# A change to a kernel

A Trainium2 kernel in raw Bass. Each change is traced through the code before it is run; then its result is given, and at the end why.

## The inputs

The reference program's inputs, by name, type and shape:

~~~text
x: float32 [64, 32, 512]
itok_B_8_3872: int32 [64]
L0_cond_log_dt: float32 [32]
L0_cond_C: float32 [32, 64, 2]
L0_cond_log_A_real: float32 [32, 64]
L0_cond_A_imag: float32 [32, 64]
L0_cond_D: float32 [32]
L0_ffn_w_gate: float32 [1376, 512]
L0_ffn_w_up: float32 [1376, 512]
L0_ffn_w_down: float32 [512, 1376]
L0_ffn_s_gate: float32 [1]
L0_ffn_s_up: float32 [1]
L0_ffn_s_down: float32 [1]
~~~

## The kernel

This version passes the check below. Parts that the changes do not touch are left out, as marked.

~~~python
from contextlib import ExitStack
import concourse.bass as bass
from concourse import mybir
P = 128
ALU = mybir.AluOpType
ACT = mybir.ActivationFunctionType
AX = mybir.AxisListType
BF16 = mybir.dt.bfloat16
F32 = mybir.dt.float32
I32 = mybir.dt.int32
ROUND = 1.5 * 2.0 ** 23
EPS = 1e-5
SQRT7 = 7.0 ** 0.5
LOG2E = 1.4426950408889634
LN2_HI, LN2_LO = 0.693145751953125, 1.42860677e-06
TWO_PI = (6.28125, 0.0019352436065673828, 6.3618434e-08)
HALF_PI = 1.5707963267948966
def adaln_ffn(nc, x, length, log_dt, C, log_A_real, A_imag, Dskip,
              w_gate, w_up, w_down, s_gate, s_up, s_down, out):
    B, H, L = x.shape
    N = log_A_real.shape[1]
    I = w_gate.shape[0]
    assert B * 2 == P and L == 4 * P and N * 2 == P and w_gate.shape[1] == L
    T = B * H // P
    KB = L // P
    IB = -(-I // P)
    IR = I - (IB - 1) * P
    HG = H // 2
    JB = 32
    JA = L // JB
    CH = [(0, 464), (464, 464), (928, I - 928)]
    NC = len(CH)
    SPLIT = 6
    IT_SPLIT = 6
    k_back = nc.dram_tensor("k_back", [H, L + P], F32, kind="Internal")
    with ExitStack() as ctx:
        def sb(name, shape, dt=F32):
            return ctx.enter_context(nc.sbuf_tensor(name, shape, dt))
        def psum(name):
            return ctx.enter_context(nc.psum_tensor(name, [P, 512], F32))
        def sem(name):
            return ctx.enter_context(nc.semaphore(name))
        gate_ps = [psum("gate_ps0"), psum("gate_ps1")]
        up_ps = [psum("up_ps0"), psum("up_ps1")]
        tr_act_ps = psum("tr_act_ps")
        tr_dve_ps = psum("tr_dve_ps")
        conv_ps = psum("conv_ps")
        down_ps = psum("down_ps")
        wt_ps = [up_ps[0], up_ps[1], gate_ps[0], gate_ps[1]]
        ident = sb("ident", [P, P])
        ident_bf = sb("ident_bf", [P, P], BF16)
        averaging = sb("averaging", [P, P])
        zeros = sb("zeros", [HG, P])
        round_col = sb("round_col", [P, 1])
        unround_col = sb("unround_col", [P, 1])
# ... lines 56 to 58 left out
        ldt_in = sb("ldt_in", [HG, 2])
# ... lines 60 to 79 left out
        f = sb("f", [P, 2, 2 * HG, JB + 1])
        ka = sb("ka", [P, 2, HG, JA])
        kb1 = sb("kb1", [P, HG, JB])
        d_sel = sb("d_sel", [P, JA])
        d_row = sb("d_row", [P, HG, JB])
        d_in = sb("d_in", [P, HG])
        k_sb = [sb(f"k_sb{g}", [JA, HG, JB]) for g in range(2)]
        raw = [sb("raw_gate", [P, IB, L]), sb("raw_up", [P, IB, L]), sb("raw_down", [P, KB, I])]
        tern = [sb("tern_gate", [P, IB, L], BF16), sb("tern_up", [P, IB, L], BF16),
                sb("tern_down", [P, KB, I], BF16)]
        gate_t = sb("gate_t", [P, KB, I], BF16)
        up_t = sb("up_t", [P, KB, I], BF16)
        down_t = sb("down_t", [P, IB, L], BF16)
# ... lines 93 to 95 left out
        scl = sb("scl", [P, 3])
        wscale = sb("wscale", [P, 3])
        wscale_dn = sb("wscale_dn", [P, 1])
        len_i = sb("len_i", [P, 1], I32)
        lens = sb("lens", [P, 1])
# ... lines 101 to 126 left out
        par_loaded = sem("par_loaded")
        rest_loaded = sem("rest_loaded")
        w_loaded = [[sem(f"w_loaded{m}{i}") for i in range(2)] for m in range(3)]
        x_loaded = [sem(f"x_loaded{p}") for p in range(2)]
        res_loaded = [sem(f"res_loaded{p}") for p in range(2)]
        toep_loaded = [sem(f"toep_loaded{p}") for p in range(2)]
        stored = [sem(f"stored{p}") for p in range(2)]
        k_stored = [sem(f"k_stored{g}") for g in range(2)]
        pool_step = sem("pool_step")
        cs_inputs = sem("cs_inputs")
        cs_ready = sem("cs_ready")
        pool_consts = sem("pool_consts")
        dve_consts = sem("dve_consts")
        dve_step = sem("dve_step")
        zeros_ready = sem("zeros_ready")
        par_packed = sem("par_packed")
        ident_ready = sem("ident_ready")
        par_turned = sem("par_turned")
        par_copied = sem("par_copied")
        tables_ready = sem("tables_ready")
        k_summed = sem("k_summed")
        k_ready = [sem(f"k_ready{g}") for g in range(2)]
        w_summed = sem("w_summed")
        w_mean_ps = sem("w_mean_ps")
        winv_ready = sem("winv_ready")
        w_rounded = sem("w_rounded")
        w_tern = [sem(f"w_tern{m}") for m in range(3)]
        w_turned = sem("w_turned")
        w_copied = sem("w_copied")
# ... lines 156 to 176 left out
        def wait(eng, s, v):
            if not isinstance(v, int) or v > 0:
                eng.wait_ge(s, v)
        def weight_part(m, i):
            n, first = (KB, KB // 2) if m == 2 else (IB, SPLIT)
            return slice(0, first) if i == 0 else slice(first, n)
        def rows(t, tile, half):
            return t[:, bass.ds(2 * tile + half, 1), :].rearrange("b h s -> b (h s)")
        FIRST, LOOP0, LOOP1, LAST = -2, 2, T - 2, T
        def iterations(eng, body, last=LAST):
            for m in range(0, LOOP0):
                body(m, m // 2, m % 2, m)
            with eng.Fori(LOOP0 // 2, LOOP1 // 2) as i:
                for p in range(2):
                    body(2 * i + p, i, p, None)
            for m in range(LOOP1, last + 1):
                body(m, m // 2, m % 2, m)
        PAR_LOADS, REST_LOADS = 5, 7
        block = ctx.enter_context(nc.Block())
        @block.sync
        def _(sp):
            for dst, src in (
                (par_in[:, 0], log_A_real.rearrange("(g h) n -> h g n", g=2)),
                (par_in[:, 1], A_imag.rearrange("(g h) n -> h g n", g=2)),
                (ldt_in[:, 0:1], log_dt[0:HG].rearrange("(h a) -> h a", a=1)),
                (ldt_in[:, 1:2], log_dt[HG:H].rearrange("(h a) -> h a", a=1)),
                (c_in[:].rearrange("h g n c -> h g (n c)"), C.rearrange("(g h) n c -> h g (n c)", g=2)),
            ):
                sp.dma_start(dst, src).then_inc(par_loaded, 16)
            def load_x(tile, j, p):
                for half in range(2):
                    sp.dma_start(x_in[p][half * B:(half + 1) * B, :], rows(x, tile, half)).then_inc(x_loaded[p], 16)
            for dst, src in (
                (d_in[0:1], Dskip[0:HG].rearrange("(a h) -> a h", a=1)),
                (d_in[N:N + 1], Dskip[HG:H].rearrange("(a h) -> a h", a=1)),
                (len_i[0:B], length.rearrange("(b a) -> b a", a=1)),
                (len_i[B:P], length.rearrange("(b a) -> b a", a=1)),
                (scl[:, 0:1], bass.AP(s_gate.tensor, 0, [[0, P], [1, 1]])),
                (scl[:, 1:2], bass.AP(s_up.tensor, 0, [[0, P], [1, 1]])),
                (scl[:, 2:3], bass.AP(s_down.tensor, 0, [[0, P], [1, 1]])),
            ):
                sp.dma_start(dst, src).then_inc(rest_loaded, 16)
            load_x(0, 0, 0)
            load_x(1, 0, 1)
            sp.wait_ge(zeros_ready, 1)
            for g in range(2):
                heads = k_back.ap()[g * HG:(g + 1) * HG]
                sp.dma_start(heads[:, L:L + P], zeros[:]).then_inc(k_stored[g], 16)
            def load_toep(tile, p):
                src = bass.AP(k_back, (2 * tile) * (L + P), [[1, P], [L + P, 2], [1, L]])
                sp.dma_start(toep[p][:], src).then_inc(toep_loaded[p], 16)
            def store_k(g):
                sp.wait_ge(k_ready[g], 1)
                dst = k_back.ap()[g * HG:(g + 1) * HG, 0:L].rearrange("h (a b) -> a h b", b=JB)
                sp.dma_start(dst, k_sb[g][:]).then_inc(k_stored[g], 16)
            store_k(0)
            sp.wait_ge(k_stored[0], 32)
            load_toep(0, 0)
            load_toep(1, 1)
            store_k(1)
            sp.wait_ge(k_stored[1], 32)
            def body(m, j, p, k):
                n = m + 2
                if k is None or k < T - 2:
                    sp.wait_ge(xt_turned, n - 1)
                    load_x(n, j + 1, p)
                    sp.wait_ge(conv_done, n - 1)
                    load_toep(n, p)
                if k is None or k >= 2:
                    sp.wait_ge(out_ready, m - 1)
                    for half in range(2):
                        sp.dma_start(rows(out, m - 2, half), o_sb[p][half * B:(half + 1) * B, :]).then_inc(stored[p], 16)
                if k is None or k < T:
                    for half in range(2):
                        sp.dma_start(x_res[p][half * B:(half + 1) * B, :], rows(x, m, half)).then_inc(res_loaded[p], 16)
            iterations(sp, body, T + 1)
            for p in range(2):
                sp.wait_ge(stored[p], 32 * (T // 2))
        @block.gpsimd
        def _(pool):
            nc.gpsimd.memset(ident[:], 0.0).then_inc(pool_consts, 1)
            nc.gpsimd.iota(steps_i, pattern=[[1, L]], base=0, channel_multiplier=0).then_inc(pool_consts, 1)
            pool.wait_ge(pool_consts, 1)
            nc.gpsimd.affine_select(out=ident[:], in_=ident[:], compare_op=ALU.not_equal, fill=1.0, base=0,
                                    pattern=[[-1, P]], channel_multiplier=1).then_inc(pool_consts, 1)
            def weight_round(m):
                pool.wait_ge(winv_ready, m + 1)
                for i in range(2):
                    s = weight_part(m, i)
                    nc.gpsimd.tensor_scalar(raw[m][:, s, :], raw[m][:, s, :], winv[:, m:m + 1], ROUND,
                                            ALU.mult, ALU.add).then_inc(w_rounded, 1)
            weight_round(0)
            steps_done = [0]
            def step(ins):
                ins.then_inc(pool_step, 1)
                steps_done[0] += 1
                pool.wait_ge(pool_step, steps_done[0])
            def both(a):
                return a.broadcast_to([P, 2, HG])
            tt = nc.gpsimd.tensor_tensor
            pool.wait_ge(cs_inputs, 1)
            w = f[:, :, 0:HG, 1]
            tt(c1[:], w, both(par[:, 2:3]), ALU.mult)
            step(tt(c2[:], w, both(par[:, 3:4]), ALU.mult))
            tt(cs[:, 0], c1[:, 0], c2[:, 1], ALU.subtract)
            step(tt(cs[:, 1], c1[:, 1], c2[:, 0], ALU.add))
            tt(c1[:], cs[:], both(avec[:, 0:1]), ALU.mult)
            step(tt(c2[:], cs[:], both(avec[:, 1:2]), ALU.mult))
            tt(cs[:, 0], c1[:, 0], c2[:, 1], ALU.add)
            step(tt(cs[:, 1], c1[:, 1], c2[:, 0], ALU.subtract))
            tt(cs[:], cs[:], both(inv_a2[:, 2:3]), ALU.mult).then_inc(cs_ready, 1)
            weight_round(1)
            weight_round(2)
        @block.tensor
        def _(pe):
# ... lines 292 to 297 left out
            def mean(m):
                pe.wait_ge(w_summed, 2 * (m + 1))
                wait(pe, winv_ready, m)
                for i in range(2):
                    mm = pe.matmul(down_ps[:, m:m + 1], averaging[:], wsum[:, m, i:i + 1],
                                   start=(i == 0), stop=(i == 1))
                mm.then_inc(w_mean_ps, 1)
            def xt(n, j, p):
                pe.wait_ge(x_loaded[p], 32 * (j + 1))
                wait(pe, xt_copied, n)
                wait(pe, it_act_copied, n - 2)
                for i in range(KB):
                    mm = pe.transpose(tr_act_ps[:, i * P:(i + 1) * P], x_in[p][:, i * P:(i + 1) * P], ident[:])
                mm.then_inc(xt_turned, 1)
            def conv(n, j, p):
                pe.wait_ge(xt_copied, n + 1)
                pe.wait_ge(toep_loaded[p], 16 * (j + 1))
                wait(pe, y_masked, n)
                for i in range(KB):
                    for half in range(2):
                        mm = pe.matmul(conv_ps[half * B:(half + 1) * B, 0:L - i * P],
                                       x_t[:, i, half * B:(half + 1) * B], toep[p][:, half, i * P:L],
                                       start=(i == 0), stop=(i == KB - 1))
                mm.then_inc(conv_done, 1)
            def qt(n):
                pe.wait_ge(y_quant, n + 1)
                wait(pe, q_copied, n)
                wait(pe, it_dve_copied, n - 1)
                for i in range(KB):
                    mm = pe.transpose(tr_dve_ps[:, i * P // 2:(i + 1) * P // 2].bitcast(BF16),
                                      y_q[:, i * P:(i + 1) * P], ident_bf[:])
                mm.then_inc(q_turned, 1)
            def turn_inner(m, g0):
                for g in range(-(-IB // 2)):
                    k = g0 + g
                    pe.wait_ge(w_tern[m], 1 if 2 * g + 2 <= SPLIT else 2)
                    if k == 2:
                        pe.wait_ge(k_ready[0], 1)
                        pe.wait_ge(k_ready[1], 1)
                    wait(pe, w_copied, k - 3)
                    bank = wt_ps[k % 4][:].bitcast(BF16).rearrange("p (k c) -> p k c", k=KB)
                    for c in range(2 * g, min(2 * g + 2, IB)):
                        r = P if c < IB - 1 else IR
                        o = (c - 2 * g) * P
                        for i in range(KB):
                            mm = pe.transpose(bank[:, i, o:o + r], tern[m][0:r, c, i * P:(i + 1) * P],
                                              ident_bf[0:r, 0:r])
                    mm.then_inc(w_turned, 1)
            def turn_down(g0):
                pe.wait_ge(relu_done, NC)
                pe.wait_ge(inter_ready, NC)
                for g in range(-(-IB // 2)):
                    k = g0 + g
                    pe.wait_ge(w_tern[2], 2)
                    wait(pe, w_copied, k - 3)
                    bank = wt_ps[k % 4][:].bitcast(BF16).rearrange("p (c o) -> p c o", c=2)
                    for c in range(2 * g, min(2 * g + 2, IB)):
                        r = P if c < IB - 1 else IR
                        for i in range(KB):
                            mm = pe.transpose(bank[0:r, c - 2 * g, i * P:(i + 1) * P],
                                              tern[2][:, i, c * P:c * P + r], ident_bf[:])
                    mm.then_inc(w_turned, 1)
            mean(0)
            pe.wait_ge(par_copied, 1)
            xt(0, 0, 0)
            mean(1)
            pe.wait_ge(tables_ready, 1)
            for g in range(2):
                one = slice(g * N, g * N + 1)
                pe.matmul(gate_ps[g][0:JA, :], d_sel[one, :], d_row[one].rearrange("p h b -> p (h b)"),
                          start=True, stop=False, skip_group_check=True)
                rows_g = slice(g * N, (g + 1) * N)
                for h in range(HG):
                    dst = gate_ps[g][0:JA, h * JB:(h + 1) * JB]
                    pe.matmul(dst, ka[rows_g, 0, h], kb1[rows_g, h], start=False, stop=False,
                              skip_group_check=True)
                    mm = pe.matmul(dst, ka[rows_g, 1, h], f[rows_g, 1, h, 0:JB], start=False,
                                   stop=(h == HG - 1), skip_group_check=True)
                mm.then_inc(k_summed, 1)
            pe.wait_ge(ident_ready, 1)
            turn_inner(0, 0)
            turn_inner(1, 6)
            conv(0, 0, 0)
            xt(1, 0, 1)
            qt(0)
            conv(1, 0, 1)
            pe.wait_ge(w_copied, 12)
            def products(m, p, c):
                c0, cn = CH[c]
                bank = (NC * p + c) % 2
                pe.wait_ge(q_copied, m + 1)
                wait(pe, relu_done, NC * m + c - 1)
                wait(pe, inter_ready, NC * m + c - 1)
                for i in range(KB):
                    pe.matmul(gate_ps[bank][:, 0:cn], q_t[p][:, i, :], gate_t[:, i, c0:c0 + cn],
                              start=(i == 0), stop=(i == KB - 1))
                    mm = pe.matmul(up_ps[bank][:, 0:cn], q_t[p][:, i, :], up_t[:, i, c0:c0 + cn],
                                   start=(i == 0), stop=(i == KB - 1))
                mm.then_inc(gu_done, 1)
            def turn_inter(m, k):
                pe.wait_ge(inter_quant, m)
                pe.wait_ge(xt_copied, m + 2 if k is None else min(k + 2, T))
                for c in range(IT_SPLIT):
                    mm = pe.transpose(tr_act_ps[:, c * P // 2:(c + 1) * P // 2].bitcast(BF16),
                                      inter_q[:, c * P:(c + 1) * P], ident_bf[:])
                mm.then_inc(it_turned, 1)
                pe.wait_ge(q_copied, m + 1 if k is None else min(k + 1, T))
                for c in range(IT_SPLIT, IB):
# ... lines 406 to 410 left out
            def down(m):
                pe.wait_ge(it_act_copied, m)
                wait(pe, out_ready, m - 1)
                for c in range(IB):
                    if c == IT_SPLIT:
                        pe.wait_ge(it_dve_copied, m)
                    r = P if c < IB - 1 else IR
                    mm = pe.matmul(down_ps[:], i_t[0:r, c, :], down_t[0:r, c, :],
                                   start=(c == 0), stop=(c == IB - 1))
                mm.then_inc(down_done, 1)
            def body(m, j, p, k):
                if k is None or k < T:
                    products(m, p, 0)
                if k is None or k >= 1:
                    turn_inter(m, k)
                if k is None or k < T:
                    products(m, p, 1)
                    products(m, p, 2)
                if k is None or k < T - 2:
                    xt(m + 2, j + 1, p)
                if k is None or k >= 1:
                    down(m)
                if k is None or k < T - 1:
                    qt(m + 1)
                if k is None or k < T - 2:
                    conv(m + 2, j + 1, p)
                if k is not None and k == 0:
                    mean(2)
                    turn_down(12)
                    pe.wait_ge(w_copied, 18)
            iterations(pe, body)
        @block.scalar
        def _(act):
            def part(tensors, m, i):
                return tensors[m][:, weight_part(m, i), :].rearrange("p c k -> p (c k)")
            def load_inner(m, w):
                full = w[0:(IB - 1) * P, :].rearrange("(c p) k -> p c k", p=P)
                act.dma_start(raw[m][:, 0:SPLIT, :], full[:, 0:SPLIT, :]).then_inc(w_loaded[m][0], 16)
                act.dma_start(raw[m][:, SPLIT:IB - 1, :], full[:, SPLIT:, :]).then_inc(w_loaded[m][1], 16)
                act.dma_start(raw[m][0:IR, IB - 1, :], w[(IB - 1) * P:I, :]).then_inc(w_loaded[m][1], 16)
            def weight_sum(m):
                for i in range(2):
                    act.wait_ge(w_loaded[m][i], 16 if m == 2 or i == 0 else 32)
                    src = part(raw, m, i)
                    nc.scalar.activation(part(tern, m, i), src, ACT.Abs,
                                         accum_out=wsum[:, m, i:i + 1]).then_inc(w_summed, 1)
            def weight_tern(m):
                for i in range(2):
                    act.wait_ge(w_rounded, 2 * m + i + 1)
                    nc.scalar.activation(part(tern, m, i), part(raw, m, i), ACT.Sign,
                                         bias=unround_col[:]).then_inc(w_tern[m], 1)
            def xt_copy(n):
                act.wait_ge(xt_turned, n + 1)
                nc.scalar.copy(x_t[:].rearrange("p k t -> p (k t)"), tr_act_ps[:]).then_inc(xt_copied, 1)
            def y_sum(n, p):
                act.wait_ge(y_masked, n + 1)
                nc.scalar.activation(y_r[:], y[:], ACT.Abs, accum_out=ysum[p][:]).then_inc(y_summed, 1)
            def y_round(n):
                act.wait_ge(yscale_ready, n + 1)
                nc.scalar.activation(y_r[:], y[:], ACT.Identity, bias=round_col[:],
                                     scale=yscale[:]).then_inc(y_rounded, 1)
            load_inner(0, w_gate)
            load_inner(1, w_up)
            down_rows = w_down.rearrange("(c p) i -> p c i", p=P)
            for i in range(2):
                s = weight_part(2, i)
                act.dma_start(raw[2][:, s, :], down_rows[:, s, :]).then_inc(w_loaded[2][i], 16)
            act.wait_ge(dve_consts, 1)
            weight_sum(0)
            xt_copy(0)
            weight_sum(1)
            weight_tern(0)
            weight_tern(1)
            xt_copy(1)
            weight_sum(2)
            y_sum(0, 0)
            y_round(0)
            def body(m, j, p, k):
                def relu_square(c):
                    cn = CH[c][1]
                    bank = (NC * p + c) % 2
                    act.wait_ge(gu_done, NC * m + c + 1)
                    wait(act, inter_ready, NC * m + c - 1)
                    nc.scalar.activation(g2[bank][:, 0:cn], gate_ps[bank][:, 0:cn], ACT.Relu,
                                         scale=gu_scale[p][:, 0:1]).then_inc(relu_done, 1)
                    act.wait_ge(relu_done, NC * m + c + 1)
                    nc.scalar.activation(g2[bank][:, 0:cn], g2[bank][:, 0:cn],
                                         ACT.Square).then_inc(g2_ready, 1)
                if k is None or k < T:
                    act.wait_ge(gu_scale_ready, m + 1)
                    relu_square(0)
                if k is None or k < T - 1:
                    y_sum(m + 1, 1 - p)
                if k is None or k >= 1:
                    act.wait_ge(it_turned, 2 * m - 1)
                    nc.scalar.copy(i_t[:, 0:IT_SPLIT, :].rearrange("p c t -> p (c t)"),
                                   tr_act_ps[:, 0:IT_SPLIT * P // 2].bitcast(BF16)).then_inc(it_act_copied, 1)
                if k is None or k < T:
                    relu_square(1)
                if k is None or k < T - 1:
                    y_round(m + 1)
                if k is None or k < T:
                    relu_square(2)
                if k is None or k < T - 2:
                    xt_copy(m + 2)
            iterations(act, body)
        @block.vector
        def _(dve):
            v = nc.vector
            count = [0]
            def mark(ins):
                ins.then_inc(dve_step, 1)
                count[0] += 1
                return count[0]
            def after(n):
                dve.wait_ge(dve_step, n)
            def step(ins):
                after(mark(ins))
# ... lines 529 to 549 left out
            FACT = [1.0]
# ... lines 551 to 656 left out
            v.scalar_tensor_tensor(out=f[:, 1, :, 1], in0=em[:], scalar=1.0, in1=tz[:, 1],
                                   op0=ALU.add, op1=ALU.mult).then_inc(cs_inputs, 1)
            dve.wait_ge(cs_inputs, 1)
            def double(k, n, heads):
                fr, fi = f[:, 0, 0:heads, 1:n + 1], f[:, 1, 0:heads, 1:n + 1]
                gr, gi = (f[:, c, 0:heads, k:k + 1].broadcast_to([P, heads, n]) for c in range(2))
# ... lines 663 to 668 left out
                n2 = mark(v.tensor_tensor(ts[0], ts[0], ts[1], ALU.subtract))
                v.tensor_tensor(f[:, 1, 0:heads, k + 1:k + n + 1], ts[2], ts[3], ALU.add)
                after(n2)
                step(v.tensor_tensor(f[:, 0, 0:heads, k + 1:k + n + 1], ts[0], fr, ALU.add))
            def weight_mean(m, step=step):
                dve.wait_ge(w_mean_ps, m + 1)
                v.tensor_tensor(wscale[:, m:m + 1], down_ps[:, m:m + 1], scl[:, m:m + 1], ALU.mult)
                step(v.tensor_scalar(weps[:, m:m + 1], down_ps[:, m:m + 1], EPS, None, ALU.add))
                v.reciprocal(winv[:, m:m + 1], weps[:, m:m + 1]).then_inc(winv_ready, 1)
            dve.wait_ge(rest_loaded, 16 * REST_LOADS)
            v.tensor_copy(lens[:], len_i[:])
            for g in range(2):
                v.tensor_copy(d_row[g * N:g * N + 1, :, 0], d_in[g * N:g * N + 1, :])
            weight_mean(0)
            k = 1
            while k < JB:
                double(k, k, 2 * HG if k < JA else HG)
                k *= 2
                if k == JA:
                    weight_mean(1)
            dve.wait_ge(cs_ready, 1)
            csr, csi = (cs[:, c].rearrange("p (h a) -> p h a", a=1).broadcast_to([P, HG, JA]) for c in range(2))
            ar, ai = f[:, 0, HG:2 * HG, 0:JA], f[:, 1, HG:2 * HG, 0:JA]
            ts = [t.rearrange("p (h a) -> p h a", h=HG) for t in pt]
            v.scalar_tensor_tensor(out=ts[0], in0=ar, scalar=1.0, in1=csr, op0=ALU.add, op1=ALU.mult)
            v.tensor_tensor(ts[1], ai, csi, ALU.mult)
            v.scalar_tensor_tensor(out=ts[2], in0=ar, scalar=1.0, in1=csi, op0=ALU.add, op1=ALU.mult)
            v.tensor_tensor(ts[3], ai, csr, ALU.mult)
            step(v.tensor_scalar(kb1[:], f[:, 0, 0:HG, 0:JB], 1.0, None, ALU.add))
            v.tensor_tensor(ka[:, 0, :, ::-1], ts[0], ts[1], ALU.subtract)
            v.scalar_tensor_tensor(out=ka[:, 1, :, ::-1], in0=ts[2], scalar=-1.0, in1=ts[3],
                                   op0=ALU.mult, op1=ALU.subtract).then_inc(tables_ready, 1)
            def weight_tern_down(i):
                dve.wait_ge(w_rounded, 4 + i + 1)
                s = weight_part(2, i)
                v.tensor_scalar(tern[2][:, s, :], raw[2][:, s, :], ROUND, -1.0,
                                ALU.subtract, ALU.max).then_inc(w_tern[2], 1)
            def weight_copy(m, g0):
                for g in range(-(-IB // 2)):
                    k = g0 + g
                    dve.wait_ge(w_turned, k + 1)
                    c = 2 * g
                    n = min(2 * P, I - c * P)
                    bank = wt_ps[k % 4][:].bitcast(BF16)
                    if m < 2:
                        dst = (gate_t, up_t)[m][:, :, c * P:c * P + n]
                        src = bank.rearrange("p (k c) -> p k c", k=KB)[:, :, 0:n]
                    elif c < IB - 1:
                        dst, src = down_t[:, c:c + 2, :], bank.rearrange("p (c o) -> p c o", c=2)
                    else:
                        dst, src = down_t[0:IR, c, :], bank[0:IR, 0:L]
                    if m < 2:
                        v.tensor_copy(dst, src).then_inc(w_copied, 1)
                    else:
                        v.tensor_scalar(dst, src, 1.0, None, ALU.min).then_inc(w_copied, 1)
            def y_mask(n):
                dve.wait_ge(conv_done, n + 1)
                v.scalar_tensor_tensor(out=y[:], in0=steps[:], scalar=lens[:], in1=conv_ps[:, ::-1],
                                       op0=ALU.is_lt, op1=ALU.mult).then_inc(y_masked, 1)
            def y_scale(n, p, step):
                dve.wait_ge(y_summed, n + 1)
                v.tensor_scalar(beta[p][:], ysum[p][:], 1.0 / L, None, ALU.mult)
                step(v.tensor_scalar(ybe[:], ysum[p][:], 1.0 / L, EPS, ALU.mult, ALU.add))
                step(v.reciprocal(yinv[:], ybe[:]))
                v.tensor_scalar(yscale[:], yinv[:], SQRT7, None, ALU.mult).then_inc(yscale_ready, 1)
            def y_quantise(n):
                dve.wait_ge(y_rounded, n + 1)
                v.tensor_scalar(y_q[:], y_r[:], ROUND, -8.0, ALU.subtract, ALU.max).then_inc(y_quant, 1)
            def q_copy(n, p):
                dve.wait_ge(q_turned, n + 1)
                v.tensor_scalar(q_t[p][:].rearrange("p k t -> p (k t)"), tr_dve_ps[:, 0:L // 2].bitcast(BF16),
                                7.0, None, ALU.min).then_inc(q_copied, 1)
            def k_copy(g):
                dve.wait_ge(k_summed, g + 1)
                v.tensor_copy(k_sb[g][:], gate_ps[g][0:JA, :].rearrange("a (h b) -> a h b", b=JB)[:, :, ::-1]
                              ).then_inc(k_ready[g], 1)
            def gu_scales(n, p):
                v.tensor_scalar(gu_scale[p][:], wscale[:, 0:2], beta[p][:], None,
                                ALU.mult).then_inc(gu_scale_ready, 1)
            k_copy(0)
            k_copy(1)
            weight_copy(0, 0)
            weight_copy(1, 6)
            y_mask(0)
            y_scale(0, 0, step)
            y_quantise(0)
            gu_scales(0, 0)
            q_copy(0, 0)
            y_mask(1)
            STEPS = 7
            BEFORE = [count[0]]
            def body(m, j, p, k):
                done = [0]
                def step(ins):
                    ins.then_inc(dve_step, 1)
                    done[0] += 1
                    dve.wait_ge(dve_step, BEFORE[0] + done[0] if k is not None
                                else BEFORE[0] + STEPS * (m - LOOP0) + done[0])
                def gated(c):
                    c0, cn = CH[c]
                    bank = (NC * p + c) % 2
                    dve.wait_ge(g2_ready, NC * m + c + 1)
                    v.scalar_tensor_tensor(out=inter[:, c0:c0 + cn], in0=up_ps[bank][:, 0:cn],
                                           scalar=gu_scale[p][:, 1:2], in1=g2[bank][:, 0:cn],
                                           op0=ALU.mult, op1=ALU.mult).then_inc(inter_ready, 1)
                    dve.wait_ge(inter_ready, NC * m + c + 1)
                    return v.tensor_reduce(imax[:, c:c + 1], inter[:, c0:c0 + cn], AX.X, ALU.max,
                                           apply_absolute_value=True)
# ... lines 777 to 780 left out
                if k is None or k >= 1:
                    dve.wait_ge(it_turned, 2 * m)
                    nb = IB - 1 - IT_SPLIT
                    v.tensor_copy(i_t[:, IT_SPLIT:IB - 1, :].rearrange("p c t -> p (c t)"),
# ... lines 785 to 793 left out
                if k is None or k < T - 1:
                    q_copy(m + 1, 1 - p)
                if k is None or k < T:
                    step(v.tensor_reduce(gamma[:], imax[:], AX.X, ALU.max))
                    if k == 0:
                        weight_mean(2, step)
                        step(v.tensor_scalar(wscale_dn[:], wscale[:, 2:3], 1.0 / 127.0, None, ALU.mult))
                    v.tensor_scalar(oscale[p][:], gamma[:], wscale_dn[:], None, ALU.mult)
                    step(v.tensor_scalar(gam127[:], gamma[:], EPS, 1.0 / 127.0, ALU.add, ALU.mult))
                    step(v.reciprocal(iscale[:], gam127[:]))
                    step(v.tensor_scalar(inter[:], inter[:], iscale[:], ROUND, ALU.mult, ALU.add))
                    v.tensor_scalar(inter_q[:], inter[:], ROUND, None, ALU.subtract).then_inc(inter_quant, 1)
                if k is None or k < T - 1:
                    gu_scales(m + 1, 1 - p)
                if k is None or k >= 1:
                    dve.wait_ge(down_done, m)
                    half = (m - 1) // 2 if k is not None else (j - 1 + p)
                    dve.wait_ge(res_loaded[1 - p], 32 * (half + 1))
                    if k is None or half > 0:
                        dve.wait_ge(stored[1 - p], 32 * half)
                    v.scalar_tensor_tensor(out=o_sb[1 - p][:], in0=down_ps[:], scalar=oscale[1 - p][:],
                                           in1=x_res[1 - p][:], op0=ALU.mult, op1=ALU.add).then_inc(out_ready, 1)
                if k is None or k < T - 2:
                    y_mask(m + 2)
                if k is not None and k == 0:
                    weight_tern_down(0)
                    weight_tern_down(1)
                    weight_copy(2, 12)
                if k is not None:
                    BEFORE[0] += done[0]
                else:
                    assert done[0] == STEPS, done
                    if p == 1:
                        BEFORE[0] += STEPS * (LOOP1 - LOOP0)
            iterations(dve, body)
_INS = ['x', 'itok_B_8_3872', 'L0_cond_log_dt', 'L0_cond_C', 'L0_cond_log_A_real', 'L0_cond_A_imag', 'L0_cond_D',
        'L0_ffn_w_gate', 'L0_ffn_w_up', 'L0_ffn_w_down', 'L0_ffn_s_gate', 'L0_ffn_s_up', 'L0_ffn_s_down']
_OUTS = [((64, 32, 512), 'float32')]
def kernel(**inputs):
# ... lines 833 to 838 left out
    for name in _INS:
        a = _np.ascontiguousarray(inputs[name])
        arrays[f"in_{name}_dram"] = a
        args.append(nc.dram_tensor(f"in_{name}_dram", a.shape, _mybir.dt.from_np(a.dtype), kind="ExternalInput").ap())
    for i, (shape, dtype) in enumerate(_OUTS):
        dt = _mybir.dt.from_np(_np.dtype(dtype))
        args.append(nc.dram_tensor(f"out_{i}_dram", shape, dt, kind="ExternalOutput").ap())
# ... lines 846 to 849 left out
~~~

## The check

Each version is built for the chip and then run in the instruction-level simulator with its race detector on. The run must end, and the outputs must be finite and agree with the reference within bounds. A version can fail by a data race, a semaphore race, a deadlock, NaN or inf, wrong values, a read of memory that it has not written, or a refusal by the build. The simulator fills memory that was never written with NaN and refuses most reads of bytes that still belong to an earlier tile.

## Change 1, to the kernel above

~~~diff
--- before.py
+++ after.py
@@ -30,6 +30,7 @@
     JA = L // JB
     CH = [(0, 464), (464, 464), (928, I - 928)]
     NC = len(CH)
+    IG = -(-IB // 2)
     SPLIT = 6
     IT_SPLIT = 6
     k_back = nc.dram_tensor("k_back", [H, L + P], F32, kind="Internal")
@@ -83,7 +84,7 @@
         d_sel = sb("d_sel", [P, JA])
         d_row = sb("d_row", [P, HG, JB])
         d_in = sb("d_in", [P, HG])
-        k_sb = [sb(f"k_sb{g}", [JA, HG, JB]) for g in range(2)]
+        k_sb = sb("k_sb", [3 * 32, HG, JB])
         raw = [sb("raw_gate", [P, IB, L]), sb("raw_up", [P, IB, L]), sb("raw_down", [P, KB, I])]
         tern = [sb("tern_gate", [P, IB, L], BF16), sb("tern_up", [P, IB, L], BF16),
                 sb("tern_down", [P, KB, I], BF16)]
@@ -131,7 +132,8 @@
         res_loaded = [sem(f"res_loaded{p}") for p in range(2)]
         toep_loaded = [sem(f"toep_loaded{p}") for p in range(2)]
         stored = [sem(f"stored{p}") for p in range(2)]
-        k_stored = [sem(f"k_stored{g}") for g in range(2)]
+        k_zeroed = sem("k_zeroed")
+        k_stored = [sem(f"k_stored{i}") for i in range(3)]
         pool_step = sem("pool_step")
         cs_inputs = sem("cs_inputs")
         cs_ready = sem("cs_ready")
@@ -145,7 +147,7 @@
         par_copied = sem("par_copied")
         tables_ready = sem("tables_ready")
         k_summed = sem("k_summed")
-        k_ready = [sem(f"k_ready{g}") for g in range(2)]
+        k_ready = sem("k_ready")
         w_summed = sem("w_summed")
         w_mean_ps = sem("w_mean_ps")
         winv_ready = sem("winv_ready")
@@ -192,49 +194,54 @@
             for m in range(LOOP1, last + 1):
                 body(m, m // 2, m % 2, m)
         PAR_LOADS, REST_LOADS = 5, 7
+        K_EARLY = 4
+        K_PARTS = [(0, 0, K_EARLY), (0, K_EARLY, HG), (1, 0, HG)]
         block = ctx.enter_context(nc.Block())
         @block.sync
         def _(sp):
             for dst, src in (
                 (par_in[:, 0], log_A_real.rearrange("(g h) n -> h g n", g=2)),
                 (par_in[:, 1], A_imag.rearrange("(g h) n -> h g n", g=2)),
-                (ldt_in[:, 0:1], log_dt[0:HG].rearrange("(h a) -> h a", a=1)),
-                (ldt_in[:, 1:2], log_dt[HG:H].rearrange("(h a) -> h a", a=1)),
                 (c_in[:].rearrange("h g n c -> h g (n c)"), C.rearrange("(g h) n c -> h g (n c)", g=2)),
             ):
                 sp.dma_start(dst, src).then_inc(par_loaded, 16)
             def load_x(tile, j, p):
                 for half in range(2):
                     sp.dma_start(x_in[p][half * B:(half + 1) * B, :], rows(x, tile, half)).then_inc(x_loaded[p], 16)
-            for dst, src in (
-                (d_in[0:1], Dskip[0:HG].rearrange("(a h) -> a h", a=1)),
-                (d_in[N:N + 1], Dskip[HG:H].rearrange("(a h) -> a h", a=1)),
-                (len_i[0:B], length.rearrange("(b a) -> b a", a=1)),
-                (len_i[B:P], length.rearrange("(b a) -> b a", a=1)),
-                (scl[:, 0:1], bass.AP(s_gate.tensor, 0, [[0, P], [1, 1]])),
-                (scl[:, 1:2], bass.AP(s_up.tensor, 0, [[0, P], [1, 1]])),
-                (scl[:, 2:3], bass.AP(s_down.tensor, 0, [[0, P], [1, 1]])),
-            ):
-                sp.dma_start(dst, src).then_inc(rest_loaded, 16)
+            def load_inner(m, w):
+                full = w[0:(IB - 1) * P, :].rearrange("(c p) k -> p c k", p=P)
+                sp.dma_start(raw[m][:, 0:SPLIT, :], full[:, 0:SPLIT, :]).then_inc(w_loaded[m][0], 16)
+                sp.dma_start(raw[m][:, SPLIT:IB - 1, :], full[:, SPLIT:, :]).then_inc(w_loaded[m][1], 16)
+                sp.dma_start(raw[m][0:IR, IB - 1, :], w[(IB - 1) * P:I, :]).then_inc(w_loaded[m][1], 16)
+            load_inner(0, w_gate)
+            load_inner(1, w_up)
             load_x(0, 0, 0)
             load_x(1, 0, 1)
+            down_rows = w_down.rearrange("(c p) i -> p c i", p=P)
+            for i in range(2):
+                s = weight_part(2, i)
+                sp.dma_start(raw[2][:, s, :], down_rows[:, s, :]).then_inc(w_loaded[2][i], 16)
             sp.wait_ge(zeros_ready, 1)
             for g in range(2):
                 heads = k_back.ap()[g * HG:(g + 1) * HG]
-                sp.dma_start(heads[:, L:L + P], zeros[:]).then_inc(k_stored[g], 16)
+                sp.dma_start(heads[:, L:L + P], zeros[:]).then_inc(k_zeroed, 16)
             def load_toep(tile, p):
                 src = bass.AP(k_back, (2 * tile) * (L + P), [[1, P], [L + P, 2], [1, L]])
                 sp.dma_start(toep[p][:], src).then_inc(toep_loaded[p], 16)
-            def store_k(g):
-                sp.wait_ge(k_ready[g], 1)
-                dst = k_back.ap()[g * HG:(g + 1) * HG, 0:L].rearrange("h (a b) -> a h b", b=JB)
-                sp.dma_start(dst, k_sb[g][:]).then_inc(k_stored[g], 16)
+            def store_k(i):
+                g, h0, h1 = K_PARTS[i]
+                sp.wait_ge(k_ready, i + 1)
+                dst = k_back.ap()[g * HG + h0:g * HG + h1, 0:L].rearrange("h (a b) -> a h b", b=JB)
+                sp.dma_start(dst, k_sb[32 * i:32 * i + JA, h0:h1, :]).then_inc(k_stored[i], 16)
             store_k(0)
-            sp.wait_ge(k_stored[0], 32)
+            sp.wait_ge(k_zeroed, 32)
+            sp.wait_ge(k_stored[0], 16)
             load_toep(0, 0)
             load_toep(1, 1)
             store_k(1)
-            sp.wait_ge(k_stored[1], 32)
+            store_k(2)
+            sp.wait_ge(k_stored[1], 16)
+            sp.wait_ge(k_stored[2], 16)
             def body(m, j, p, k):
                 n = m + 2
                 if k is None or k < T - 2:
@@ -254,6 +261,16 @@
                 sp.wait_ge(stored[p], 32 * (T // 2))
         @block.gpsimd
         def _(pool):
+            for dst, src in (
+                (d_in[0:1], Dskip[0:HG].rearrange("(a h) -> a h", a=1)),
+                (d_in[N:N + 1], Dskip[HG:H].rearrange("(a h) -> a h", a=1)),
+                (len_i[0:B], length.rearrange("(b a) -> b a", a=1)),
+                (len_i[B:P], length.rearrange("(b a) -> b a", a=1)),
+                (scl[:, 0:1], bass.AP(s_gate.tensor, 0, [[0, P], [1, 1]])),
+                (scl[:, 1:2], bass.AP(s_up.tensor, 0, [[0, P], [1, 1]])),
+                (scl[:, 2:3], bass.AP(s_down.tensor, 0, [[0, P], [1, 1]])),
+            ):
+                pool.dma_start(dst, src).then_inc(rest_loaded, 16)
             nc.gpsimd.memset(ident[:], 0.0).then_inc(pool_consts, 1)
             nc.gpsimd.iota(steps_i, pattern=[[1, L]], base=0, channel_multiplier=0).then_inc(pool_consts, 1)
             pool.wait_ge(pool_consts, 1)
@@ -327,13 +344,10 @@
                     mm = pe.transpose(tr_dve_ps[:, i * P // 2:(i + 1) * P // 2].bitcast(BF16),
                                       y_q[:, i * P:(i + 1) * P], ident_bf[:])
                 mm.then_inc(q_turned, 1)
-            def turn_inner(m, g0):
-                for g in range(-(-IB // 2)):
+            def turn_inner(m, g0, groups):
+                for g in groups:
                     k = g0 + g
                     pe.wait_ge(w_tern[m], 1 if 2 * g + 2 <= SPLIT else 2)
-                    if k == 2:
-                        pe.wait_ge(k_ready[0], 1)
-                        pe.wait_ge(k_ready[1], 1)
                     wait(pe, w_copied, k - 3)
                     bank = wt_ps[k % 4][:].bitcast(BF16).rearrange("p (k c) -> p k c", k=KB)
                     for c in range(2 * g, min(2 * g + 2, IB)):
@@ -346,7 +360,7 @@
             def turn_down(g0):
                 pe.wait_ge(relu_done, NC)
                 pe.wait_ge(inter_ready, NC)
-                for g in range(-(-IB // 2)):
+                for g in range(IG):
                     k = g0 + g
                     pe.wait_ge(w_tern[2], 2)
                     wait(pe, w_copied, k - 3)
@@ -361,27 +375,33 @@
             pe.wait_ge(par_copied, 1)
             xt(0, 0, 0)
             mean(1)
+            pe.wait_ge(ident_ready, 1)
+            turn_inner(0, 0, range(4))
             pe.wait_ge(tables_ready, 1)
-            for g in range(2):
-                one = slice(g * N, g * N + 1)
-                pe.matmul(gate_ps[g][0:JA, :], d_sel[one, :], d_row[one].rearrange("p h b -> p (h b)"),
-                          start=True, stop=False, skip_group_check=True)
-                rows_g = slice(g * N, (g + 1) * N)
-                for h in range(HG):
-                    dst = gate_ps[g][0:JA, h * JB:(h + 1) * JB]
-                    pe.matmul(dst, ka[rows_g, 0, h], kb1[rows_g, h], start=False, stop=False,
-                              skip_group_check=True)
-                    mm = pe.matmul(dst, ka[rows_g, 1, h], f[rows_g, 1, h, 0:JB], start=False,
-                                   stop=(h == HG - 1), skip_group_check=True)
-                mm.then_inc(k_summed, 1)
-            pe.wait_ge(ident_ready, 1)
-            turn_inner(0, 0)
-            turn_inner(1, 6)
+            def k_head(i, h):
+                g = K_PARTS[i][0]
+                one, rows_g = slice(g * N, g * N + 1), slice(g * N, (g + 1) * N)
+                dst = tr_dve_ps[32 * i:32 * i + JA, h * JB:(h + 1) * JB]
+                pe.matmul(dst, d_sel[one, :], d_row[one, h], start=True, stop=False)
+                pe.matmul(dst, ka[rows_g, 0, h], kb1[rows_g, h], start=False, stop=False)
+                return pe.matmul(dst, ka[rows_g, 1, h], f[rows_g, 1, h, 0:JB], start=False, stop=True)
+            for h in range(K_EARLY):
+                mm = k_head(0, h)
+            mm.then_inc(k_summed, 1)
+            for h in range(HG):
+                k_head(2, h)
+                if h >= K_EARLY:
+                    mm = k_head(1, h)
+            mm.then_inc(k_summed, 1)
+            turn_inner(0, 0, range(4, IG))
+            turn_inner(1, IG, range(0, 2))
             conv(0, 0, 0)
             xt(1, 0, 1)
+            turn_inner(1, IG, range(2, IG))
+            conv(1, 0, 1)
+            pe.wait_ge(k_ready, 3)
             qt(0)
-            conv(1, 0, 1)
-            pe.wait_ge(w_copied, 12)
+            pe.wait_ge(w_copied, 2 * IG)
             def products(m, p, c):
                 c0, cn = CH[c]
                 bank = (NC * p + c) % 2
@@ -436,18 +456,13 @@
                     conv(m + 2, j + 1, p)
                 if k is not None and k == 0:
                     mean(2)
-                    turn_down(12)
-                    pe.wait_ge(w_copied, 18)
+                    turn_down(2 * IG)
+                    pe.wait_ge(w_copied, 3 * IG)
             iterations(pe, body)
         @block.scalar
         def _(act):
             def part(tensors, m, i):
                 return tensors[m][:, weight_part(m, i), :].rearrange("p c k -> p (c k)")
-            def load_inner(m, w):
-                full = w[0:(IB - 1) * P, :].rearrange("(c p) k -> p c k", p=P)
-                act.dma_start(raw[m][:, 0:SPLIT, :], full[:, 0:SPLIT, :]).then_inc(w_loaded[m][0], 16)
-                act.dma_start(raw[m][:, SPLIT:IB - 1, :], full[:, SPLIT:, :]).then_inc(w_loaded[m][1], 16)
-                act.dma_start(raw[m][0:IR, IB - 1, :], w[(IB - 1) * P:I, :]).then_inc(w_loaded[m][1], 16)
             def weight_sum(m):
                 for i in range(2):
                     act.wait_ge(w_loaded[m][i], 16 if m == 2 or i == 0 else 32)
@@ -469,20 +484,17 @@
                 act.wait_ge(yscale_ready, n + 1)
                 nc.scalar.activation(y_r[:], y[:], ACT.Identity, bias=round_col[:],
                                      scale=yscale[:]).then_inc(y_rounded, 1)
-            load_inner(0, w_gate)
-            load_inner(1, w_up)
-            down_rows = w_down.rearrange("(c p) i -> p c i", p=P)
-            for i in range(2):
-                s = weight_part(2, i)
-                act.dma_start(raw[2][:, s, :], down_rows[:, s, :]).then_inc(w_loaded[2][i], 16)
+            for g in range(2):
+                act.dma_start(ldt_in[:, g:g + 1],
+                              log_dt[g * HG:(g + 1) * HG].rearrange("(h a) -> h a", a=1)).then_inc(par_loaded, 16)
             act.wait_ge(dve_consts, 1)
             weight_sum(0)
-            xt_copy(0)
             weight_sum(1)
             weight_tern(0)
+            xt_copy(0)
             weight_tern(1)
+            weight_sum(2)
             xt_copy(1)
-            weight_sum(2)
             y_sum(0, 0)
             y_round(0)
             def body(m, j, p, k):
@@ -672,13 +684,9 @@
                 step(v.tensor_tensor(f[:, 0, 0:heads, k + 1:k + n + 1], ts[0], fr, ALU.add))
             def weight_mean(m, step=step):
                 dve.wait_ge(w_mean_ps, m + 1)
-                v.tensor_tensor(wscale[:, m:m + 1], down_ps[:, m:m + 1], scl[:, m:m + 1], ALU.mult)
+                v.tensor_copy(wscale[:, m:m + 1], down_ps[:, m:m + 1])
                 step(v.tensor_scalar(weps[:, m:m + 1], down_ps[:, m:m + 1], EPS, None, ALU.add))
                 v.reciprocal(winv[:, m:m + 1], weps[:, m:m + 1]).then_inc(winv_ready, 1)
-            dve.wait_ge(rest_loaded, 16 * REST_LOADS)
-            v.tensor_copy(lens[:], len_i[:])
-            for g in range(2):
-                v.tensor_copy(d_row[g * N:g * N + 1, :, 0], d_in[g * N:g * N + 1, :])
             weight_mean(0)
             k = 1
             while k < JB:
@@ -694,6 +702,9 @@
             v.tensor_tensor(ts[1], ai, csi, ALU.mult)
             v.scalar_tensor_tensor(out=ts[2], in0=ar, scalar=1.0, in1=csi, op0=ALU.add, op1=ALU.mult)
             v.tensor_tensor(ts[3], ai, csr, ALU.mult)
+            dve.wait_ge(rest_loaded, 16 * REST_LOADS)
+            for g in range(2):
+                v.tensor_copy(d_row[g * N:g * N + 1, :, 0], d_in[g * N:g * N + 1, :])
             step(v.tensor_scalar(kb1[:], f[:, 0, 0:HG, 0:JB], 1.0, None, ALU.add))
             v.tensor_tensor(ka[:, 0, :, ::-1], ts[0], ts[1], ALU.subtract)
             v.scalar_tensor_tensor(out=ka[:, 1, :, ::-1], in0=ts[2], scalar=-1.0, in1=ts[3],
@@ -703,8 +714,8 @@
                 s = weight_part(2, i)
                 v.tensor_scalar(tern[2][:, s, :], raw[2][:, s, :], ROUND, -1.0,
                                 ALU.subtract, ALU.max).then_inc(w_tern[2], 1)
-            def weight_copy(m, g0):
-                for g in range(-(-IB // 2)):
+            def weight_copy(m, g0, groups=range(IG)):
+                for g in groups:
                     k = g0 + g
                     dve.wait_ge(w_turned, k + 1)
                     c = 2 * g
@@ -738,17 +749,24 @@
                 dve.wait_ge(q_turned, n + 1)
                 v.tensor_scalar(q_t[p][:].rearrange("p k t -> p (k t)"), tr_dve_ps[:, 0:L // 2].bitcast(BF16),
                                 7.0, None, ALU.min).then_inc(q_copied, 1)
-            def k_copy(g):
-                dve.wait_ge(k_summed, g + 1)
-                v.tensor_copy(k_sb[g][:], gate_ps[g][0:JA, :].rearrange("a (h b) -> a h b", b=JB)[:, :, ::-1]
-                              ).then_inc(k_ready[g], 1)
+            def k_copy(i):
+                g, h0, h1 = K_PARTS[i]
+                dve.wait_ge(k_summed, min(i, 1) + 1)
+                rows_i = slice(32 * i, 32 * i + JA)
+                bank = tr_dve_ps[rows_i, :].rearrange("a (h b) -> a h b", b=JB)
+                v.tensor_copy(k_sb[rows_i, h0:h1, :], bank[:, h0:h1, ::-1]).then_inc(k_ready, 1)
             def gu_scales(n, p):
                 v.tensor_scalar(gu_scale[p][:], wscale[:, 0:2], beta[p][:], None,
                                 ALU.mult).then_inc(gu_scale_ready, 1)
+            weight_copy(0, 0, range(0, 2))
             k_copy(0)
+            weight_copy(0, 0, range(2, 4))
+            v.tensor_copy(lens[:], len_i[:])
+            v.tensor_tensor(wscale[:, 0:2], wscale[:, 0:2], scl[:, 0:2], ALU.mult)
             k_copy(1)
-            weight_copy(0, 0)
-            weight_copy(1, 6)
+            k_copy(2)
+            weight_copy(0, 0, range(4, IG))
+            weight_copy(1, IG)
             y_mask(0)
             y_scale(0, 0, step)
             y_quantise(0)
@@ -797,7 +815,8 @@
                     step(v.tensor_reduce(gamma[:], imax[:], AX.X, ALU.max))
                     if k == 0:
                         weight_mean(2, step)
-                        step(v.tensor_scalar(wscale_dn[:], wscale[:, 2:3], 1.0 / 127.0, None, ALU.mult))
+                        step(v.scalar_tensor_tensor(out=wscale_dn[:], in0=wscale[:, 2:3], scalar=1.0 / 127.0,
+                                                    in1=scl[:, 2:3], op0=ALU.mult, op1=ALU.mult))
                     v.tensor_scalar(oscale[p][:], gamma[:], wscale_dn[:], None, ALU.mult)
                     step(v.tensor_scalar(gam127[:], gamma[:], EPS, 1.0 / 127.0, ALU.add, ALU.mult))
                     step(v.reciprocal(iscale[:], gam127[:]))
@@ -818,7 +837,7 @@
                 if k is not None and k == 0:
                     weight_tern_down(0)
                     weight_tern_down(1)
-                    weight_copy(2, 12)
+                    weight_copy(2, 2 * IG)
                 if k is not None:
                     BEFORE[0] += done[0]
                 else:
~~~

### Trace

1. Hunks in diff order.
 - `IG` is added.
 - `k_sb` becomes one `[96, HG, JB]` tensor.
 - `k_zeroed` is added, `k_stored` has three members, and `k_ready` is one semaphore.
 - SP: `log_dt` moves to ACT, the seven small loads move to Pool, and the weight loads come to SP. `store_k` has three parts.
 - PE: the `k_ready` wait at `k == 2` goes. The kernel table moves from `gate_ps` to `tr_dve_ps` quadrants 0, 1 and 2. Four weight groups run before it, and `conv(1)` precedes `qt(0)`.
 - ACT: `xt_copy(0)`, `xt_copy(1)` and `weight_sum(2)` change places.
 - DVE: `wscale` is first copied raw and multiplied by `scl` later. The `lens` and `d_row` copies move, `k_copy` has three parts, and `wscale_dn` includes `scl`.

2. Shapes. L=512 gives JA=16 and JB=32; H=32 gives HG=16. `h * JB` reaches 480+32=512 columns, one full bank. Rows are 0:16, 32:48 and 64:80, legal output starts in three quadrants. `k_sb` costs 2048 bytes per partition against 4096 for the former pair. Sixteen blocks of 32 match the `"h (a b) -> a h b"` destination.

3. Does `start=True` per head damage an earlier sum? Each `k_head` issues three matmuls on the same 32 columns and closes with `stop=True` before the next head. The Trainium skill's page "PSUM — Partial Sum Buffer" says that start clears bits, not data, over the bank and the written quadrants. Finished heads therefore keep their data. At h=4, `k_head(2, 4)` closes in quadrant 2 before `k_head(1, 4)` opens in quadrant 1. The dropped `skip_group_check` leaves no overlapping open group.

4. Can `k_copy(0)` collide with the later matmuls in the same bank? It reads partitions 0:16, heads 0 to 3, after `k_summed` 1. PE then writes only partitions 32:48 and 64:80. The same page reports that different quadrants of one bank are safe for two engines. `k_copy(1)` and `k_copy(2)` wait for 2, put on `k_head(1, 15)`, the last matmul of the block. Parts 1 and 2 use different row halves, but never the same quadrant; the measured row-tile collision is within one bank and quadrant. This is the least comfortable access, because the quoted vendor wording names the whole bank.

5. Who else uses `tr_dve_ps`? `qt(0)` overwrites it after `pe.wait_ge(k_ready, 3)`, so all three copies are complete. Earlier parameter work on PE is partly left out; `par_copied` is waited for before the table. With the table out of `gate_ps`, the removed wait at `k == 2` protected nothing that remains.

6. Weight banks. Groups 0 to 3 use four distinct banks without a copy wait. k=4 waits for `w_copied` 1, k=5 for 2, k=6 for 3, k=7 for 4, k=8 for 5 and k=11 for 8. DVE copies k=0,1, then 2,3, then 4,5, then 6 to 11, which is the increasing order of `w_turned`. The finals 12 and 18 equal 2*IG and 3*IG.

7. Is there a cycle at start? `mean(0)` needs `weight_sum(0)`, fed by SP loads issued before any SP wait. DVE gives `winv_ready` 1, Pool rounds matrix 0, and ACT runs `weight_sum(1)` before `weight_tern(0)`. `mean(1)` no longer depends on `xt_copy(0)`. Groups 0 to 3 need `w_tern[0]` 2 only. DVE builds the tables without waiting for `w_turned`. `ident_ready` is produced in unseen lines, so its place is not visible.

8. Is there a cycle in the middle? `k_copy(0)` gives `k_ready` 1, then SP stores and loads both toep tiles. `conv(0)` needs these and `xt_copied` 1, which precedes `weight_tern(1)`. Groups 6 and 7 need `weight_tern(1)`, fed by `weight_round(1)` after the Pool chain. `xt(1)` follows `conv(0)`, and ACT reaches `xt_copy(1)` after `weight_sum(2)`. `conv(1)` needs `y_masked` 1, which DVE gives after copy 11 and `conv_done` 1; PE has already turned group 11. `y_sum(0)` and `y_round(0)` follow, then `y_quant` 1 frees `qt(0)`. DVE reaches `y_mask(1)` after `q_copy(0)`. Every link advances.

9. `x_t` is one buffer. `xt_copy(1)` waits for `xt_turned` 2, whose transposes follow `conv(0)` on PE. The page "TensorE: Matmul & The Clock Gate" states that matmuls complete in program order, so `conv(0)` has finished reading. `xt(2)` in body 0 still follows `conv(1)`.

10. DRAM. Tiles 0 and 1 read heads 0 to 3, exactly part 0, plus the zero tail. SP waits for `k_zeroed` 32 and `k_stored[0]` 16, both full totals. Part 1 writes heads 4:16 and part 2 heads 16:32, disjoint from those reads. Both are waited for before body 0 loads tile 2. The highest column read is 127+511=638 of 640.

11. Are the moved small loads waited for? `rest_loaded` 112 is seven loads of 16, before the first printed read of `d_in`, and `len_i` and `scl` are read later still. `d_row` is complete before `tables_ready`, since `step` on `kb1` follows. `par_loaded` still totals 80, three from SP and two from ACT; its waiting line is left out, and a full-total wait stays valid across queues.

12. Same-engine reads on DVE: the `lens` copy and the `wscale` product carry no increment. Is `y_mask(0)` ordered after `lens`? Weight copy k=4 follows both and brings `w_copied` to 5. PE waits for 5 at k=8, raises `w_turned` to 9, and DVE waits for 9 before copy 8. Completion therefore returns to DVE before `y_mask(0)` and `gu_scales(0, 0)`. The input of the product is older than several `step` waits.

13. Values. `wscale[:, 0:2]` becomes mean times `scl` before use; `winv` comes from `weps`, which still reads `down_ps`. In body 0 the `step` in `weight_mean(2)` completes the `wscale` copy before `wscale_dn` reads it, and the product is mean × 1/127 × `scl`. The step count remains one for one, and the loop's 7 steps are untouched.

14. Weighing: no printed line yields a certain fault. The riskiest new access is DVE reading quadrant 0 of `tr_dve_ps` while PE writes quadrants 1 and 2; `dst = tr_dve_ps[32 * i:32 * i + JA, ...]` closes it. The reuse by `qt(0)` is closed by `pe.wait_ge(k_ready, 3)`. A pass is forecast, with a bank-conflict report as the leading alternative.

Verdict before the run: it passes the check (chance of passing: 80 in 100).

### Result

The version passed the check.

## Why change 1 passed

A near version failed with a data race:

~~~text
PsumBankConflict: PSUM bank conflict (core 0): DVE READ(tr_dve_ps) and the earlier PE WRITE(tr_dve_ps) both use PSUM bank 5, partitions 0-31, and nothing orders them: the earlier instruction is PE instruction #67 and engine DVE is only synchronized with PE instructions through #57.
Prior Instruction I-352 :  PE Matmult out=[dt.float32@tr_dve_ps_set+224:[[512, 16], [1, 32]]] in=[dt.float32@d_row_set+224:[[512, 1], [1, 32]], dt.float32@d_sel_set:[[16, 1], [1, 16]]] start_tensor_calc=True stop_tensor_calc=False tile_size=(32, 32) tile_position=(0, 0) 
[cut]
~~~

From that version to this one:

~~~diff
--- before.py
+++ after.py
@@ -48,5 +48,4 @@
         conv_ps = psum("conv_ps")
         down_ps = psum("down_ps")
-        k_ps = [tr_dve_ps, conv_ps]
         wt_ps = [up_ps[0], up_ps[1], gate_ps[0], gate_ps[1]]
         ident = sb("ident", [P, P])
@@ -86,5 +85,5 @@
         d_row = sb("d_row", [P, HG, JB])
         d_in = sb("d_in", [P, HG])
-        k_sb = [sb(f"k_sb{g}", [JA, HG, JB]) for g in range(2)]
+        k_sb = sb("k_sb", [3 * 32, HG, JB])
         raw = [sb("raw_gate", [P, IB, L]), sb("raw_up", [P, IB, L]), sb("raw_down", [P, KB, I])]
         tern = [sb("tern_gate", [P, IB, L], BF16), sb("tern_up", [P, IB, L], BF16),
@@ -196,5 +195,6 @@
                 body(m, m // 2, m % 2, m)
         PAR_LOADS, REST_LOADS = 5, 7
-        K_PARTS = [(0, 0, 4), (0, 4, HG), (1, 0, HG)]
+        K_EARLY = 4
+        K_PARTS = [(0, 0, K_EARLY), (0, K_EARLY, HG), (1, 0, HG)]
         block = ctx.enter_context(nc.Block())
         @block.sync
@@ -233,5 +233,5 @@
                 sp.wait_ge(k_ready, i + 1)
                 dst = k_back.ap()[g * HG + h0:g * HG + h1, 0:L].rearrange("h (a b) -> a h b", b=JB)
-                sp.dma_start(dst, k_sb[g][:, h0:h1, :]).then_inc(k_stored[i], 16)
+                sp.dma_start(dst, k_sb[32 * i:32 * i + JA, h0:h1, :]).then_inc(k_stored[i], 16)
             store_k(0)
             sp.wait_ge(k_zeroed, 32)
@@ -379,20 +379,26 @@
             turn_inner(0, 0, range(4))
             pe.wait_ge(tables_ready, 1)
-            for g, h0, h1 in K_PARTS:
-                one = slice(g * N, g * N + 1)
-                rows_g = slice(g * N, (g + 1) * N)
-                bank = k_ps[g][0:JA, :].rearrange("a (h b) -> a h b", b=JB)
-                for h in range(h0, h1):
-                    pe.matmul(bank[:, h], d_sel[one, :], d_row[one, h], start=True, stop=False)
-                    pe.matmul(bank[:, h], ka[rows_g, 0, h], kb1[rows_g, h], start=False, stop=False)
-                    mm = pe.matmul(bank[:, h], ka[rows_g, 1, h], f[rows_g, 1, h, 0:JB], start=False, stop=True)
-                mm.then_inc(k_summed, 1)
+            def k_head(i, h):
+                g = K_PARTS[i][0]
+                one, rows_g = slice(g * N, g * N + 1), slice(g * N, (g + 1) * N)
+                dst = tr_dve_ps[32 * i:32 * i + JA, h * JB:(h + 1) * JB]
+                pe.matmul(dst, d_sel[one, :], d_row[one, h], start=True, stop=False)
+                pe.matmul(dst, ka[rows_g, 0, h], kb1[rows_g, h], start=False, stop=False)
+                return pe.matmul(dst, ka[rows_g, 1, h], f[rows_g, 1, h, 0:JB], start=False, stop=True)
+            for h in range(K_EARLY):
+                mm = k_head(0, h)
+            mm.then_inc(k_summed, 1)
+            for h in range(HG):
+                k_head(2, h)
+                if h >= K_EARLY:
+                    mm = k_head(1, h)
+            mm.then_inc(k_summed, 1)
             turn_inner(0, 0, range(4, IG))
             turn_inner(1, IG, range(0, 2))
-            pe.wait_ge(k_ready, 3)
             conv(0, 0, 0)
             xt(1, 0, 1)
             turn_inner(1, IG, range(2, IG))
             conv(1, 0, 1)
+            pe.wait_ge(k_ready, 3)
             qt(0)
             pe.wait_ge(w_copied, 2 * IG)
@@ -746,7 +752,8 @@
             def k_copy(i):
                 g, h0, h1 = K_PARTS[i]
-                dve.wait_ge(k_summed, i + 1)
-                v.tensor_copy(k_sb[g][:, h0:h1, :], k_ps[g][0:JA, :].rearrange("a (h b) -> a h b", b=JB)[:, h0:h1, ::-1]
-                              ).then_inc(k_ready, 1)
+                dve.wait_ge(k_summed, min(i, 1) + 1)
+                rows_i = slice(32 * i, 32 * i + JA)
+                bank = tr_dve_ps[rows_i, :].rearrange("a (h b) -> a h b", b=JB)
+                v.tensor_copy(k_sb[rows_i, h0:h1, :], bank[:, h0:h1, ::-1]).then_inc(k_ready, 1)
             def gu_scales(n, p):
                 v.tensor_scalar(gu_scale[p][:], wscale[:, 0:2], beta[p][:], None,
~~~

The likeliest break is `k_copy(0)`. It reads heads 0 to 3 of `tr_dve_ps` once `k_summed` is 1, while PE goes on writing the other heads, and nothing orders the two.

In the near version heads 4 to 15 of group 0 went to the same rows, `k_ps[g][0:JA, :]`. The message names a DVE read of `tr_dve_ps` against PE instruction #67 in bank 5, partitions 0-31, with DVE synchronised only through #57. Offset 224 is 7 × 32, so #67 is the first matmul of head 7. Three matmuls per head after #57 also reach head 7 at #67. Separate columns did not help.

Here `dst = tr_dve_ps[32 * i:32 * i + JA, h * JB:(h + 1) * JB]` puts the later parts at partitions 32 to 47 and 64 to 79. Quadrant 0 receives no further write until `qt(0)`, which stands behind `pe.wait_ge(k_ready, 3)`. `dve.wait_ge(k_summed, min(i, 1) + 1)` holds the other two copies until both later parts are complete.

The deciding rule is that two engines are kept apart per bank and 32-partition quadrant. The Trainium skill's page "PSUM — Partial Sum Buffer" states it, and the message's "partitions 0-31" agrees. That page also reports different quadrants of one bank running clean on trn2. This kernel was not run on a chip.

The trace in hindsight. The forecast was right. Step 4 decided it: PE writes only partitions 32:48 and 64:80 while `k_copy(0)` reads 0:16. Step 5 closed the later reuse by `qt(0)`.

The bank waits, the 112 and 80 totals, the 638 of 640 and the chain from `w_copied` 5 to `w_turned` 9 recount correctly.

The pass settles, for the simulator, the bank-conflict doubt kept in step 14 and its acceptance of the dropped `skip_group_check`. It does not settle the vendor's whole-bank wording on row tiles raised in step 4; that was not run on a chip. The producer of `ident_ready` in step 7, the earlier PE work in step 5 and the `par_loaded` wait in step 11 rested on left-out lines.

To carry over. When a change lets one engine read part of a PSUM bank while TensorE still fills other parts, check that the later writes fall in another 32-partition quadrant or bank, because disjoint columns do not separate them. Then check that the next full reuse of the bank waits for every reader.
